# A change to a kernel

A Trainium2 kernel in Tile for eight cores. Each change is traced through the code before it is run; then its result is given, and at the end why.

## The inputs

From the reference program:

~~~python
kernel_name = 'mk_flamingo_gated_d1_seqx_r8_7691e2'
~~~

The reference program's inputs, by name, type and shape, before any split over the cores:

~~~text
x: bfloat16 [8, 56, 128]
ctx_1024: bfloat16 [8, 1500, 128]
g_xattn: bfloat16 [1]
g_ffn: bfloat16 [1]
L0_xattn_w_q: bfloat16 [128, 128]
L0_xattn_w_k: bfloat16 [128, 128]
L0_xattn_w_v: bfloat16 [128, 128]
L0_xattn_w_o: bfloat16 [128, 128]
L0_ffn_gate_w: bfloat16 [8, 128]
L0_ffn_gate_up_w: bfloat16 [8, 1024, 128]
L0_ffn_down_w: bfloat16 [8, 128, 512]
~~~

## The kernel

This version passes the check below.

~~~python
import math
import ml_dtypes
import numpy as np
from concourse import mybir
BF = mybir.dt.bfloat16
F32 = mybir.dt.float32
ACTF = mybir.ActivationFunctionType
ALU = mybir.AluOpType
T, S, D, H, HD = 56, 1500, 128, 16, 8
E, F = 8, 512
KT, KS = 12, 125
EPS = 1e-5
def input_shard_spec():
    sh = ("core_a", "core_b", "hbm")
    return {"x": (sh, None, None), "ctx_1024": (sh, None, None)}
def kernel(tc, ins, outs):
    nc = tc.nc
    x_in, ctx_in = ins["x"], ins["ctx_1024"]
    out = outs[0]
    j = np.arange(128)
    mask8 = ((j[:, None] // 8) % 8 == np.arange(8)[None, :]).astype(np.float32)
    mask4 = ((j[:, None] // 8) % 4 == np.arange(4)[None, :]).astype(np.float32)
    constf = nc.inline_tensor(np.concatenate([mask8, mask4, np.eye(128, dtype=np.float32)], axis=1), name="constf")
    constb = nc.inline_tensor(np.eye(128, dtype=np.float32).astype(ml_dtypes.bfloat16), name="constb")
    with (
        tc.sbuf_pool(name="sb", bufs=1) as sb,
        tc.sbuf_pool(name="wk", bufs=4) as wk,
        tc.psum_pool(name="ps", bufs=3) as ps,
        tc.psum_pool(name="pa", bufs=1) as pa,
    ):
        x_t = sb.tile([T, D], BF, name="x_t")
        nc.scalar.dma_start(out=x_t[:], in_=x_in[0])
        wq_t = sb.tile([128, 128], BF, name="wq_t")
        nc.scalar.dma_start(out=wq_t[:], in_=ins["L0_xattn_w_q"][:, :])
        idb = sb.tile([128, 128], BF, name="idb")
        nc.gpsimd.dma_start(out=idb[:], in_=constb[:])
        cf = sb.tile([128, 140], F32, name="cf")
        nc.gpsimd.dma_start(out=cf[:], in_=constf[:])
        wk_t = sb.tile([128, 128], BF, name="wk_t")
        nc.scalar.dma_start(out=wk_t[:], in_=ins["L0_xattn_w_k"][:, :])
        wv_t = sb.tile([128, 128], BF, name="wv_t")
        nc.gpsimd.dma_start(out=wv_t[:], in_=ins["L0_xattn_w_v"][:, :])
        wo_t = sb.tile([128, 128], BF, name="wo_t")
        nc.gpsimd.dma_start(out=wo_t[:], in_=ins["L0_xattn_w_o"][:, :])
        gw_t = sb.tile([E, 128], BF, name="gw_t")
        nc.gpsimd.dma_start(out=gw_t[:], in_=ins["L0_ffn_gate_w"][:, :])
        g_t = sb.tile([T, 2], BF, name="g_t")
        nc.gpsimd.dma_start(out=g_t[:, 0:1], in_=ins["g_xattn"][:].partition_broadcast(T))
        nc.gpsimd.dma_start(out=g_t[:, 1:2], in_=ins["g_ffn"][:].partition_broadcast(T))
        ctxT = sb.tile([128, 1536], BF, name="ctxT")
        ctxT2 = sb.tile([128, 16], BF, name="ctxT2")
        nc.sync.dma_start_transpose(out=ctxT[:, 0:1488], in_=ctx_in[0, 0:1488, :])
        nc.sync.dma_start_transpose(out=ctxT2[:, :], in_=ctx_in[0, 1484:1500, :])
        guT = sb.tile([128, E * 2 * F], BF, name="guT")
        gu_flat = ins["L0_ffn_gate_up_w"][:, :, :].rearrange("e f h -> (e f) h")
        for i in range(4):
            nc.sync.dma_start_transpose(out=guT[:, i * 2048:(i + 1) * 2048], in_=gu_flat[i * 2048:(i + 1) * 2048, :])
        dnT = sb.tile([128, 4, E * 128], BF, name="dnT")
        dn_flat = ins["L0_ffn_down_w"][:, :, :].rearrange("e h f -> (e h) f")
        for i in range(2):
            nc.sync.dma_start_transpose(out=dnT[:, :, i * 512:(i + 1) * 512], in_=dn_flat[i * 512:(i + 1) * 512, :])
        m8 = cf[:, 0:8]
        m4 = cf[:, 8:12]
        idf = cf[:, 12:140]
        ones = sb.tile([128, 128], BF, name="ones")
        nc.gpsimd.memset(ones[:], 1.0)
        eps_t = sb.tile([T, 1], F32, name="eps_t")
        nc.gpsimd.memset(eps_t[:], -0.5)
        tg = sb.tile([T, 2], F32, name="tg")
        nc.scalar.activation(tg[:], g_t[:], ACTF.Tanh)
        def layernorm(dst, src, nm):
            st = wk.tile([T, 6], F32, name="st" + nm)
            mv = wk.tile([T, 2], F32, name="mv" + nm)
            ve = wk.tile([T, 1], F32, name="ve" + nm)
            rs = wk.tile([T, 1], F32, name="rs" + nm)
            nc.vector.bn_stats(out=st[:], in_=src)
            nc.vector.bn_aggr(out=mv[:], in_=st[:])
            nc.vector.tensor_scalar_add(out=ve[:], in0=mv[:, 1:2], scalar1=EPS)
            nc.gpsimd.tensor_tensor(out=rs[:], in0=ve[:], in1=eps_t[:], op=ALU.pow)
            nc.vector.tensor_scalar(out=dst, in0=src, scalar1=mv[:, 0:1], scalar2=rs[:], op0=ALU.subtract, op1=ALU.mult)
        def transpose_in(w, rows, name):
            p = ps.tile([128, 128], BF, tag="s", name="tp" + name)
            nc.tensor.transpose(p[:, 0:rows], w, idb[0:rows, 0:rows])
            o = sb.tile([128, rows], BF, name="o" + name)
            nc.vector.tensor_copy(o[:], p[:, 0:rows])
            return o
        wqT = transpose_in(wq_t[:], 128, "wqT")
        wkT = transpose_in(wk_t[:], 128, "wkT")
        xn = sb.tile([T, D], BF, name="xn")
        layernorm(xn[:], x_t[:], "1")
        xnT = transpose_in(xn[:], T, "xnT")
        q_ps = ps.tile([128, 2, 512], F32, tag="s", name="q_ps")
        nc.tensor.matmul(q_ps[:, 0, 0:T], lhsT=wqT[:], rhs=xnT[:], start=True, stop=True)
        qbd = sb.tile([128, 8, T], BF, name="qbd")
        nc.vector.scalar_tensor_tensor(
            out=qbd[:], in0=q_ps[:, 0:1, 0:T].broadcast_to([128, 8, T]), scalar=1.0 / math.sqrt(HD),
            in1=m8.unsqueeze(2).broadcast_to([128, 8, T]), op0=ALU.mult, op1=ALU.mult)
        wvT = transpose_in(wv_t[:], 128, "wvT")
        nc.vector.tensor_copy(ctxT[:, 1488:1500], ctxT2[:, 4:16])
        kT = sb.tile([128, 1536], BF, name="kT")
        vv = sb.tile([128, KT, 128], BF, name="vv")
        for c in range(3):
            kp = ps.tile([128, 2, 512], F32, tag="s", name="kp")
            nc.tensor.matmul(kp[:, 0, 0:500], lhsT=wkT[:], rhs=ctxT[:, c * 500:(c + 1) * 500], start=True, stop=True)
            nc.vector.tensor_copy(kT[:, c * 500:(c + 1) * 500], kp[:, 0, 0:500])
            vp = ps.tile([128, 2, 512], F32, tag="s", name="vp")
            for i in range(4):
                k = c * 4 + i
                nc.tensor.matmul(vp[0:KS, 0, i * 128:(i + 1) * 128], lhsT=ctxT[:, k * KS:(k + 1) * KS], rhs=wvT[:], start=True, stop=True)
            nc.vector.tensor_copy(vv[0:KS, c * 4:(c + 1) * 4, :], vp[0:KS, 0, :].rearrange("p (a b) -> p a b", a=4))
        acc = pa.tile([128, 512], F32, name="acc")
        qb = qbd[:].rearrange("p a b -> p (a b)")
        def scores(k):
            s = ps.tile([128, 2, 512], F32, tag="s", name="s")
            for r in range(2):
                nc.tensor.matmul(s[0:KS, r, 0:448], lhsT=kT[64 * r:64 * r + 64, k * KS:(k + 1) * KS], rhs=qb[64 * r:64 * r + 64, :], start=True, stop=True)
            return s
        def expo(s):
            p = wk.tile([128, 2, 448], BF, tag="p", name="p")
            nc.scalar.activation(p[0:KS], s[0:KS, :, 0:448], ACTF.Exp)
            return p
        def attnv(k, p):
            pf = p[:].rearrange("p a b -> p (a b)")
            for w in range(2):
                for g in range(4):
                    lhs = vv[0:KS, k, 32 * g:32 * g + 32] if w == 0 else ones[0:KS, 0:32]
                    nc.tensor.matmul(acc[32 * g:32 * g + 32, w * 224:(w + 1) * 224], lhsT=lhs, rhs=pf[0:KS, 224 * g:224 * (g + 1)],
                                     start=(k == 0 and w == 0), stop=(k == KT - 1), skip_group_check=True, tile_position=(0, 32 * g))
        for k in range(KT):
            attnv(k, expo(scores(k)))
        woT = transpose_in(wo_t[:], 128, "woT")
        gwT_p = ps.tile([128, 128], BF, tag="s", name="gwT_p")
        nc.tensor.transpose(gwT_p[:, 0:E], gw_t[:], idb[0:E, 0:E])
        gwT = sb.tile([128, E], F32, name="gwT")
        nc.vector.tensor_copy(gwT[:], gwT_p[:, 0:E])
        rinv = sb.tile([128, 224], F32, name="rinv")
        nc.vector.reciprocal(rinv[:], acc[:, 224:448])
        om = sb.tile([128, 4, T], F32, name="om")
        nc.vector.tensor_tensor(out=om[:], in0=acc[:, 0:224].rearrange("p (a b) -> p a b", a=4), in1=m4.unsqueeze(2).broadcast_to([128, 4, T]), op=ALU.mult)
        on = sb.tile([128, 4, T], BF, name="on")
        nc.vector.tensor_tensor(out=on[:], in0=om[:], in1=rinv[:].rearrange("p (a b) -> p a b", a=4), op=ALU.mult)
        wo_ps = pa.tile([128, 512], F32, tag="acc", name="wo_ps")
        for hh in range(4):
            nc.tensor.matmul(wo_ps[0:T, 0:128], lhsT=on[:, hh, :], rhs=woT[:], start=(hh == 0), stop=(hh == 3))
        x1 = sb.tile([T, D], F32, name="x1")
        nc.vector.scalar_tensor_tensor(out=x1[:], in0=wo_ps[0:T, 0:128], scalar=tg[:, 0:1], in1=x_t[:], op0=ALU.mult, op1=ALU.add)
        xn2 = sb.tile([T, D], F32, name="xn2")
        layernorm(xn2[:], x1[:], "2")
        t2 = ps.tile([128, 128], F32, tag="s", name="t2")
        nc.tensor.transpose(t2[:, 0:T], xn2[:], idf[0:T, 0:T])
        x2b = sb.tile([128, T], BF, name="x2b")
        nc.vector.tensor_copy(x2b[:], t2[:, 0:T])
        x2f = sb.tile([128, T], F32, name="x2f")
        nc.scalar.copy(x2f[:], t2[:, 0:T])
        lg = pa.tile([128, 512], F32, tag="misc", name="lg")
        nc.tensor.matmul(lg[0:T, 0:E], lhsT=x2f[:], rhs=gwT[:], start=True, stop=True)
        lgs = sb.tile([T, E], F32, name="lgs")
        nc.vector.tensor_copy(lgs[:], lg[0:T, 0:E])
        mx = sb.tile([T, 8], F32, name="mx")
        nc.vector.max(out=mx[:], in_=lgs[:])
        dl = sb.tile([T, 1], F32, name="dl")
        nc.vector.tensor_tensor(out=dl[:], in0=mx[:, 0:1], in1=mx[:, 1:2], op=ALU.subtract)
        th = sb.tile([T, 1], F32, name="th")
        nc.scalar.activation(th[:], dl[:], ACTF.Tanh, scale=0.5)
        w1 = sb.tile([T, 1], F32, name="w1")
        nc.vector.tensor_scalar(out=w1[:], in0=th[:], scalar1=0.5, scalar2=0.5, op0=ALU.mult, op1=ALU.add)
        w2 = sb.tile([T, 1], F32, name="w2")
        nc.vector.tensor_scalar(out=w2[:], in0=th[:], scalar1=-0.5, scalar2=0.5, op0=ALU.mult, op1=ALU.add)
        c2 = sb.tile([T, E], F32, name="c2")
        nc.vector.tensor_scalar(out=c2[:], in0=lgs[:], scalar1=mx[:, 1:2], scalar2=w2[:], op0=ALU.is_equal, op1=ALU.mult)
        c1 = sb.tile([T, E], F32, name="c1")
        nc.vector.tensor_scalar(out=c1[:], in0=lgs[:], scalar1=mx[:, 0:1], scalar2=w1[:], op0=ALU.is_equal, op1=ALU.mult)
        cc = sb.tile([T, E], F32, name="cc")
        nc.vector.tensor_tensor(out=cc[:], in0=c1[:], in1=c2[:], op=ALU.add)
        dg = sb.tile([T, E, T], BF, name="dg")
        nc.vector.tensor_tensor(out=dg[:], in0=cc[:].unsqueeze(2).broadcast_to([T, E, T]),
                                in1=idf[0:T, 0:T].unsqueeze(1).broadcast_to([T, E, T]), op=ALU.mult)
        cb = pa.tile([128, 512], F32, tag="misc", name="cb")
        nc.tensor.matmul(cb[:, 0:448], lhsT=ones[0:T, :], rhs=dg[:].rearrange("p a b -> p (a b)"), start=True, stop=True)
        xs = sb.tile([128, E, T], BF, name="xs")
        nc.vector.tensor_tensor(out=xs[:], in0=cb[:, 0:448].rearrange("p (a b) -> p a b", a=E),
                                in1=x2b[:].unsqueeze(1).broadcast_to([128, E, T]), op=ALU.mult)
        y_ps = pa.tile([128, 512], F32, tag="acc", name="y_ps")
        for ep in range(4):
            gp = ps.tile([128, 2, 512], F32, tag="s", name="gp")
            for half in range(2):
                for ei in range(2):
                    e = ep * 2 + ei
                    for fc in range(4):
                        col = e * 1024 + half * 512 + fc * 128
                        dst = gp[:, half, (ei * 4 + fc) * T:(ei * 4 + fc + 1) * T]
                        rhs = x2b[:] if half == 0 else xs[:, e, :]
                        nc.tensor.matmul(dst, lhsT=guT[:, col:col + 128], rhs=rhs, start=True, stop=True)
            gl = wk.tile([128, 448], F32, tag="gl", name="gl")
            nc.scalar.activation(gl[:], gp[:, 0, 0:448], ACTF.Gelu)
            h = wk.tile([128, 8, T], BF, tag="h", name="h")
            nc.vector.tensor_tensor(out=h[:].rearrange("p a b -> p (a b)"), in0=gp[:, 1, 0:448], in1=gl[:], op=ALU.mult)
            for ei in range(2):
                e = ep * 2 + ei
                for fc in range(4):
                    nc.tensor.matmul(y_ps[0:T, 0:128], lhsT=h[:, ei * 4 + fc, :], rhs=dnT[:, fc, e * 128:(e + 1) * 128],
                                     start=(ep == 0 and ei == 0 and fc == 0), stop=(ep == 3 and ei == 1 and fc == 3))
        yo = sb.tile([T, D], BF, name="yo")
        nc.vector.scalar_tensor_tensor(out=yo[:], in0=y_ps[0:T, 0:128], scalar=tg[:, 1:2], in1=x1[:], op0=ALU.mult, op1=ALU.add)
        every = sb.tile([T, 8, D], BF, name="every")
        with tc.collective(replica_groups=[list(range(8))], shared_outs=[every[:]], sems=1) as cc_:
            (recv,) = cc_.sems
            inc = cc_.remote_dma_broadcast_einops(every[:], yo[:], remote_sem=recv, repeat="R p f -> S p R f")
            cc_.wait_inc(recv, inc, acquire=[every[:]])
        nc.sync.dma_start(out=out[:, :, :].rearrange("r p f -> p r f"), in_=every[:])
~~~

## The check

Each version is built for the chip and then run in the instruction-level simulator with its race detector on. The run must end, and the outputs must be finite and agree with the reference within bounds. A version can fail by a data race, a semaphore race, a deadlock, NaN or inf, wrong values, a read of memory that it has not written, or a refusal by the build. The simulator fills memory that was never written with NaN and refuses most reads of bytes that still belong to an earlier tile. Tile gives a tile its slot at its first write; tiles of one tag take their slots in the order in which the code first writes them, while other ready work may be reordered; a deadlock over slots is found when the kernel is built.

## Change 1, to the kernel above

~~~diff
--- before.py
+++ after.py
@@ -1,15 +1,18 @@
 import math
-import ml_dtypes
-import numpy as np
 from concourse import mybir
 BF = mybir.dt.bfloat16
 F32 = mybir.dt.float32
 ACTF = mybir.ActivationFunctionType
 ALU = mybir.AluOpType
+ENG = mybir.EngineType
 T, S, D, H, HD = 56, 1500, 128, 16, 8
 E, F = 8, 512
-KT, KS = 12, 125
+TP = 64
+KS = 128
+KT = 12
+ROWS = [min(KS, S - k * KS) for k in range(KT)]
 EPS = 1e-5
+BANK = 2048
 def input_shard_spec():
     sh = ("core_a", "core_b", "hbm")
     return {"x": (sh, None, None), "ctx_1024": (sh, None, None)}
@@ -17,194 +20,335 @@
     nc = tc.nc
     x_in, ctx_in = ins["x"], ins["ctx_1024"]
     out = outs[0]
-    j = np.arange(128)
-    mask8 = ((j[:, None] // 8) % 8 == np.arange(8)[None, :]).astype(np.float32)
-    mask4 = ((j[:, None] // 8) % 4 == np.arange(4)[None, :]).astype(np.float32)
-    constf = nc.inline_tensor(np.concatenate([mask8, mask4, np.eye(128, dtype=np.float32)], axis=1), name="constf")
-    constb = nc.inline_tensor(np.eye(128, dtype=np.float32).astype(ml_dtypes.bfloat16), name="constb")
+    pe, ve, ac, gp = nc.tensor, nc.vector, nc.scalar, nc.gpsimd
     with (
         tc.sbuf_pool(name="sb", bufs=1) as sb,
-        tc.sbuf_pool(name="wk", bufs=4) as wk,
-        tc.psum_pool(name="ps", bufs=3) as ps,
-        tc.psum_pool(name="pa", bufs=1) as pa,
+        tc.psum_pool(name="ps", bufs=1) as ps,
     ):
-        x_t = sb.tile([T, D], BF, name="x_t")
-        nc.scalar.dma_start(out=x_t[:], in_=x_in[0])
-        wq_t = sb.tile([128, 128], BF, name="wq_t")
-        nc.scalar.dma_start(out=wq_t[:], in_=ins["L0_xattn_w_q"][:, :])
-        idb = sb.tile([128, 128], BF, name="idb")
-        nc.gpsimd.dma_start(out=idb[:], in_=constb[:])
-        cf = sb.tile([128, 140], F32, name="cf")
-        nc.gpsimd.dma_start(out=cf[:], in_=constf[:])
-        wk_t = sb.tile([128, 128], BF, name="wk_t")
-        nc.scalar.dma_start(out=wk_t[:], in_=ins["L0_xattn_w_k"][:, :])
-        wv_t = sb.tile([128, 128], BF, name="wv_t")
-        nc.gpsimd.dma_start(out=wv_t[:], in_=ins["L0_xattn_w_v"][:, :])
-        wo_t = sb.tile([128, 128], BF, name="wo_t")
-        nc.gpsimd.dma_start(out=wo_t[:], in_=ins["L0_xattn_w_o"][:, :])
-        gw_t = sb.tile([E, 128], BF, name="gw_t")
-        nc.gpsimd.dma_start(out=gw_t[:], in_=ins["L0_ffn_gate_w"][:, :])
-        g_t = sb.tile([T, 2], BF, name="g_t")
-        nc.gpsimd.dma_start(out=g_t[:, 0:1], in_=ins["g_xattn"][:].partition_broadcast(T))
-        nc.gpsimd.dma_start(out=g_t[:, 1:2], in_=ins["g_ffn"][:].partition_broadcast(T))
-        ctxT = sb.tile([128, 1536], BF, name="ctxT")
-        ctxT2 = sb.tile([128, 16], BF, name="ctxT2")
-        nc.sync.dma_start_transpose(out=ctxT[:, 0:1488], in_=ctx_in[0, 0:1488, :])
-        nc.sync.dma_start_transpose(out=ctxT2[:, :], in_=ctx_in[0, 1484:1500, :])
-        guT = sb.tile([128, E * 2 * F], BF, name="guT")
-        gu_flat = ins["L0_ffn_gate_up_w"][:, :, :].rearrange("e f h -> (e f) h")
-        for i in range(4):
-            nc.sync.dma_start_transpose(out=guT[:, i * 2048:(i + 1) * 2048], in_=gu_flat[i * 2048:(i + 1) * 2048, :])
-        dnT = sb.tile([128, 4, E * 128], BF, name="dnT")
-        dn_flat = ins["L0_ffn_down_w"][:, :, :].rearrange("e h f -> (e h) f")
-        for i in range(2):
-            nc.sync.dma_start_transpose(out=dnT[:, :, i * 512:(i + 1) * 512], in_=dn_flat[i * 512:(i + 1) * 512, :])
-        m8 = cf[:, 0:8]
-        m4 = cf[:, 8:12]
-        idf = cf[:, 12:140]
-        ones = sb.tile([128, 128], BF, name="ones")
-        nc.gpsimd.memset(ones[:], 1.0)
-        eps_t = sb.tile([T, 1], F32, name="eps_t")
-        nc.gpsimd.memset(eps_t[:], -0.5)
-        tg = sb.tile([T, 2], F32, name="tg")
-        nc.scalar.activation(tg[:], g_t[:], ACTF.Tanh)
-        def layernorm(dst, src, nm):
-            st = wk.tile([T, 6], F32, name="st" + nm)
-            mv = wk.tile([T, 2], F32, name="mv" + nm)
-            ve = wk.tile([T, 1], F32, name="ve" + nm)
-            rs = wk.tile([T, 1], F32, name="rs" + nm)
-            nc.vector.bn_stats(out=st[:], in_=src)
-            nc.vector.bn_aggr(out=mv[:], in_=st[:])
-            nc.vector.tensor_scalar_add(out=ve[:], in0=mv[:, 1:2], scalar1=EPS)
-            nc.gpsimd.tensor_tensor(out=rs[:], in0=ve[:], in1=eps_t[:], op=ALU.pow)
-            nc.vector.tensor_scalar(out=dst, in0=src, scalar1=mv[:, 0:1], scalar2=rs[:], op0=ALU.subtract, op1=ALU.mult)
-        def transpose_in(w, rows, name):
-            p = ps.tile([128, 128], BF, tag="s", name="tp" + name)
-            nc.tensor.transpose(p[:, 0:rows], w, idb[0:rows, 0:rows])
-            o = sb.tile([128, rows], BF, name="o" + name)
-            nc.vector.tensor_copy(o[:], p[:, 0:rows])
-            return o
-        wqT = transpose_in(wq_t[:], 128, "wqT")
-        wkT = transpose_in(wk_t[:], 128, "wkT")
-        xn = sb.tile([T, D], BF, name="xn")
-        layernorm(xn[:], x_t[:], "1")
-        xnT = transpose_in(xn[:], T, "xnT")
-        q_ps = ps.tile([128, 2, 512], F32, tag="s", name="q_ps")
-        nc.tensor.matmul(q_ps[:, 0, 0:T], lhsT=wqT[:], rhs=xnT[:], start=True, stop=True)
-        qbd = sb.tile([128, 8, T], BF, name="qbd")
-        nc.vector.scalar_tensor_tensor(
-            out=qbd[:], in0=q_ps[:, 0:1, 0:T].broadcast_to([128, 8, T]), scalar=1.0 / math.sqrt(HD),
-            in1=m8.unsqueeze(2).broadcast_to([128, 8, T]), op0=ALU.mult, op1=ALU.mult)
-        wvT = transpose_in(wv_t[:], 128, "wvT")
-        nc.vector.tensor_copy(ctxT[:, 1488:1500], ctxT2[:, 4:16])
-        kT = sb.tile([128, 1536], BF, name="kT")
-        vv = sb.tile([128, KT, 128], BF, name="vv")
-        for c in range(3):
-            kp = ps.tile([128, 2, 512], F32, tag="s", name="kp")
-            nc.tensor.matmul(kp[:, 0, 0:500], lhsT=wkT[:], rhs=ctxT[:, c * 500:(c + 1) * 500], start=True, stop=True)
-            nc.vector.tensor_copy(kT[:, c * 500:(c + 1) * 500], kp[:, 0, 0:500])
-            vp = ps.tile([128, 2, 512], F32, tag="s", name="vp")
-            for i in range(4):
-                k = c * 4 + i
-                nc.tensor.matmul(vp[0:KS, 0, i * 128:(i + 1) * 128], lhsT=ctxT[:, k * KS:(k + 1) * KS], rhs=wvT[:], start=True, stop=True)
-            nc.vector.tensor_copy(vv[0:KS, c * 4:(c + 1) * 4, :], vp[0:KS, 0, :].rearrange("p (a b) -> p a b", a=4))
-        acc = pa.tile([128, 512], F32, name="acc")
-        qb = qbd[:].rearrange("p a b -> p (a b)")
-        def scores(k):
-            s = ps.tile([128, 2, 512], F32, tag="s", name="s")
+        def bank(name, b, n=1, dt=F32):
+            per = 512 if dt == F32 else 1024
+            shape = [128, per] if n == 1 else [128, n, per]
+            return ps.tile(shape, dt, name=name, offset=b * BANK)
+        def sbt(shape, dt, name):
+            return sb.tile(shape, dt, name=name)
+        with tc.manual_schedule(engines={ENG.PE, ENG.Activation, ENG.DVE, ENG.Pool, ENG.SP}):
+            ac.preload_act_table_set("natural_log_exp_and_others")
+            x_t = sbt([T, D], BF, "x_t")
+            nc.sync.dma_start(out=x_t[:], in_=x_in[0])
+            ctxT = sbt([128, 1536], BF, "ctxT")
+            nc.sync.dma_start_transpose(out=ctxT[:, 0:512], in_=ctx_in[0, 0:512, :])
+            nc.sync.dma_start_transpose(out=ctxT[:, 512:1488], in_=ctx_in[0, 512:1488, :])
+            ctxT2 = sbt([128, 16], BF, "ctxT2")
+            nc.sync.dma_start_transpose(out=ctxT2[:, :], in_=ctx_in[0, 1484:1500, :])
+            wq_t = sbt([128, 128], BF, "wq_t")
+            ac.dma_start(out=wq_t[:], in_=ins["L0_xattn_w_q"][:, :])
+            wk_t = sbt([128, 128], BF, "wk_t")
+            ac.dma_start(out=wk_t[:], in_=ins["L0_xattn_w_k"][:, :])
+            onesb = sbt([128, 128], BF, "onesb")
+            gp.memset(onesb[:], 1.0)
+            idb = sbt([128, 128], BF, "idb")
+            gp.affine_select(out=idb[:], in_=onesb[:], pattern=[[-1, 128]], compare_op=ALU.is_equal, fill=0.0, base=0, channel_multiplier=1)
+            wv_t = sbt([128, 128], BF, "wv_t")
+            gp.dma_start(out=wv_t[:], in_=ins["L0_xattn_w_v"][:, :])
+            m16 = sbt([128, H, T], BF, "m16")
+            m16a = sbt([128, H, T], BF, "m16a")
+            ve.memset(m16a[:], 1.0)
+            wrm = sbt([128, 512], BF, "wrm")
+            ve.memset(wrm[:], 0.5)
+            gp.affine_select(out=m16[:], in_=m16a[:], pattern=[[-8, H], [0, T]], compare_op=ALU.is_ge, fill=0.0, base=0, channel_multiplier=1)
+            gp.affine_select(out=m16[:], in_=m16[:], pattern=[[8, H], [0, T]], compare_op=ALU.is_ge, fill=0.0, base=7, channel_multiplier=-1)
+            g_t = sbt([128, 2], BF, "g_t")
+            gp.dma_start(out=g_t[:, 0:1], in_=ins["g_xattn"][:].partition_broadcast(128))
+            gp.dma_start(out=g_t[:, 1:2], in_=ins["g_ffn"][:].partition_broadcast(128))
+            wo_t = sbt([128, 128], BF, "wo_t")
+            gp.dma_start(out=wo_t[:], in_=ins["L0_xattn_w_o"][:, :])
+            gw_t = sbt([E, 128], BF, "gw_t")
+            gp.dma_start(out=gw_t[:], in_=ins["L0_ffn_gate_w"][:, :])
+            vv = sbt([128, KT, 8, 17], BF, "vv")
+            gp.memset(vv[:, :, :, 16:17], 1.0)
+            pbuf = [sbt([128, H, TP], BF, f"pbuf{i}") for i in range(3)]
+            for i in range(3):
+                gp.memset(pbuf[i][:, :, T:TP], 1.0)
+            onesd = sbt([128, 128], F32, "onesd")
+            gp.memset(onesd[:], 1.0 / D)
+            idf = sbt([128, 128], F32, "idf")
+            gp.tensor_copy(idf[:], idb[:])
+            pm = sbt([128, 2], F32, "pm")
+            gp.memset(pm[:], 1.0)
+            ccb = sbt([128, E], BF, "ccb")
+            gp.memset(ccb[:], 0.0)
+            guT = sbt([128, E * 2 * F], BF, "guT")
+            gu_flat = ins["L0_ffn_gate_up_w"][:, :, :].rearrange("e f h -> (e f) h")
+            for i in range(4):
+                nc.sync.dma_start_transpose(out=guT[:, i * 2048:(i + 1) * 2048], in_=gu_flat[i * 2048:(i + 1) * 2048, :])
+            dnT = sbt([128, 4, E * 128], BF, "dnT")
+            dn_flat = ins["L0_ffn_down_w"][:, :, :].rearrange("e h f -> (e h) f")
+            for i in range(2):
+                nc.sync.dma_start_transpose(out=dnT[:, :, i * 512:(i + 1) * 512], in_=dn_flat[i * 512:(i + 1) * 512, :])
+            nwarm = [0]
+            def warm(b, n, cols=512):
+                for _ in range(n):
+                    w = ps.tile([128, 512], F32, name=f"warm{nwarm[0]}", offset=b * BANK)
+                    nwarm[0] += 1
+                    pe.matmul(w[:, 0:cols], lhsT=wrm[:, 0:128], rhs=wrm[:, 0:cols], start=True, stop=True)
+            def mm(o, l, r, start=True, stop=True, **kw):
+                pe.matmul(o, lhsT=l, rhs=r, start=start, stop=stop, **kw)
+            warm(7, 5)
+            t_wq = bank("t_wq", 0, dt=BF)
+            pe.transpose(t_wq[:, 0:128], wq_t[:], idb[:])
+            t_wk = bank("t_wk", 1, dt=BF)
+            pe.transpose(t_wk[:, 0:128], wk_t[:], idb[:])
+            st = sbt([T, 6], F32, "st")
+            mv = sbt([T, 2], F32, "mv")
+            lnv = sbt([T, 1], F32, "lnv")
+            rs = sbt([T, 1], F32, "rs")
+            ve.bn_stats(out=st[:], in_=x_t[:])
+            ve.bn_aggr(out=mv[:], in_=st[:])
+            epsb = sbt([128, 1], F32, "epsb")
+            ve.memset(epsb[:], EPS)
+            ac.activation(lnv[:], mv[:, 1:2], ACTF.Ln, bias=epsb[0:T, :])
+            ac.activation(rs[:], lnv[:], ACTF.Exp, scale=-0.5)
+            wqT = sbt([128, 128], BF, "wqT")
+            ve.tensor_copy(wqT[:], t_wq[:, 0:128])
+            wkT = sbt([128, 128], BF, "wkT")
+            ve.tensor_copy(wkT[:], t_wk[:, 0:128])
+            xn = sbt([T, D], BF, "xn")
+            ve.tensor_scalar(out=xn[:], in0=x_t[:], scalar1=mv[:, 0:1], scalar2=rs[:], op0=ALU.subtract, op1=ALU.mult)
+            warm(7, 1)
+            t_xn = bank("t_xn", 2, dt=BF)
+            pe.transpose(t_xn[:, 0:T], xn[:], idb[0:T, 0:T])
+            xnT = sbt([128, T], BF, "xnT")
+            ve.tensor_copy(xnT[:], t_xn[:, 0:T])
+            kT = sbt([128, 1536], BF, "kT")
+            def kproj(c, b):
+                n = min(512, S - c * 512)
+                kp = bank(f"kp{c}", b)
+                mm(kp[:, 0:n], wkT[:], ctxT[:, c * 512:c * 512 + n])
+                return kp, n
+            kp0, _ = kproj(0, 5)
+            ac.copy(kT[:, 0:512], kp0[:, :])
+            q_ps = bank("q_ps", 3)
+            mm(q_ps[:, 0:T], wqT[:], xnT[:])
+            qs = sbt([128, T], BF, "qs")
+            ve.tensor_scalar_mul(out=qs[:], in0=q_ps[:, 0:T], scalar1=1.0 / math.sqrt(HD))
+            qbd = sbt([128, H, T], BF, "qbd")
             for r in range(2):
-                nc.tensor.matmul(s[0:KS, r, 0:448], lhsT=kT[64 * r:64 * r + 64, k * KS:(k + 1) * KS], rhs=qb[64 * r:64 * r + 64, :], start=True, stop=True)
-            return s
-        def expo(s):
-            p = wk.tile([128, 2, 448], BF, tag="p", name="p")
-            nc.scalar.activation(p[0:KS], s[0:KS, :, 0:448], ACTF.Exp)
-            return p
-        def attnv(k, p):
-            pf = p[:].rearrange("p a b -> p (a b)")
-            for w in range(2):
-                for g in range(4):
-                    lhs = vv[0:KS, k, 32 * g:32 * g + 32] if w == 0 else ones[0:KS, 0:32]
-                    nc.tensor.matmul(acc[32 * g:32 * g + 32, w * 224:(w + 1) * 224], lhsT=lhs, rhs=pf[0:KS, 224 * g:224 * (g + 1)],
-                                     start=(k == 0 and w == 0), stop=(k == KT - 1), skip_group_check=True, tile_position=(0, 32 * g))
-        for k in range(KT):
-            attnv(k, expo(scores(k)))
-        woT = transpose_in(wo_t[:], 128, "woT")
-        gwT_p = ps.tile([128, 128], BF, tag="s", name="gwT_p")
-        nc.tensor.transpose(gwT_p[:, 0:E], gw_t[:], idb[0:E, 0:E])
-        gwT = sb.tile([128, E], F32, name="gwT")
-        nc.vector.tensor_copy(gwT[:], gwT_p[:, 0:E])
-        rinv = sb.tile([128, 224], F32, name="rinv")
-        nc.vector.reciprocal(rinv[:], acc[:, 224:448])
-        om = sb.tile([128, 4, T], F32, name="om")
-        nc.vector.tensor_tensor(out=om[:], in0=acc[:, 0:224].rearrange("p (a b) -> p a b", a=4), in1=m4.unsqueeze(2).broadcast_to([128, 4, T]), op=ALU.mult)
-        on = sb.tile([128, 4, T], BF, name="on")
-        nc.vector.tensor_tensor(out=on[:], in0=om[:], in1=rinv[:].rearrange("p (a b) -> p a b", a=4), op=ALU.mult)
-        wo_ps = pa.tile([128, 512], F32, tag="acc", name="wo_ps")
-        for hh in range(4):
-            nc.tensor.matmul(wo_ps[0:T, 0:128], lhsT=on[:, hh, :], rhs=woT[:], start=(hh == 0), stop=(hh == 3))
-        x1 = sb.tile([T, D], F32, name="x1")
-        nc.vector.scalar_tensor_tensor(out=x1[:], in0=wo_ps[0:T, 0:128], scalar=tg[:, 0:1], in1=x_t[:], op0=ALU.mult, op1=ALU.add)
-        xn2 = sb.tile([T, D], F32, name="xn2")
-        layernorm(xn2[:], x1[:], "2")
-        t2 = ps.tile([128, 128], F32, tag="s", name="t2")
-        nc.tensor.transpose(t2[:, 0:T], xn2[:], idf[0:T, 0:T])
-        x2b = sb.tile([128, T], BF, name="x2b")
-        nc.vector.tensor_copy(x2b[:], t2[:, 0:T])
-        x2f = sb.tile([128, T], F32, name="x2f")
-        nc.scalar.copy(x2f[:], t2[:, 0:T])
-        lg = pa.tile([128, 512], F32, tag="misc", name="lg")
-        nc.tensor.matmul(lg[0:T, 0:E], lhsT=x2f[:], rhs=gwT[:], start=True, stop=True)
-        lgs = sb.tile([T, E], F32, name="lgs")
-        nc.vector.tensor_copy(lgs[:], lg[0:T, 0:E])
-        mx = sb.tile([T, 8], F32, name="mx")
-        nc.vector.max(out=mx[:], in_=lgs[:])
-        dl = sb.tile([T, 1], F32, name="dl")
-        nc.vector.tensor_tensor(out=dl[:], in0=mx[:, 0:1], in1=mx[:, 1:2], op=ALU.subtract)
-        th = sb.tile([T, 1], F32, name="th")
-        nc.scalar.activation(th[:], dl[:], ACTF.Tanh, scale=0.5)
-        w1 = sb.tile([T, 1], F32, name="w1")
-        nc.vector.tensor_scalar(out=w1[:], in0=th[:], scalar1=0.5, scalar2=0.5, op0=ALU.mult, op1=ALU.add)
-        w2 = sb.tile([T, 1], F32, name="w2")
-        nc.vector.tensor_scalar(out=w2[:], in0=th[:], scalar1=-0.5, scalar2=0.5, op0=ALU.mult, op1=ALU.add)
-        c2 = sb.tile([T, E], F32, name="c2")
-        nc.vector.tensor_scalar(out=c2[:], in0=lgs[:], scalar1=mx[:, 1:2], scalar2=w2[:], op0=ALU.is_equal, op1=ALU.mult)
-        c1 = sb.tile([T, E], F32, name="c1")
-        nc.vector.tensor_scalar(out=c1[:], in0=lgs[:], scalar1=mx[:, 0:1], scalar2=w1[:], op0=ALU.is_equal, op1=ALU.mult)
-        cc = sb.tile([T, E], F32, name="cc")
-        nc.vector.tensor_tensor(out=cc[:], in0=c1[:], in1=c2[:], op=ALU.add)
-        dg = sb.tile([T, E, T], BF, name="dg")
-        nc.vector.tensor_tensor(out=dg[:], in0=cc[:].unsqueeze(2).broadcast_to([T, E, T]),
-                                in1=idf[0:T, 0:T].unsqueeze(1).broadcast_to([T, E, T]), op=ALU.mult)
-        cb = pa.tile([128, 512], F32, tag="misc", name="cb")
-        nc.tensor.matmul(cb[:, 0:448], lhsT=ones[0:T, :], rhs=dg[:].rearrange("p a b -> p (a b)"), start=True, stop=True)
-        xs = sb.tile([128, E, T], BF, name="xs")
-        nc.vector.tensor_tensor(out=xs[:], in0=cb[:, 0:448].rearrange("p (a b) -> p a b", a=E),
-                                in1=x2b[:].unsqueeze(1).broadcast_to([128, E, T]), op=ALU.mult)
-        y_ps = pa.tile([128, 512], F32, tag="acc", name="y_ps")
-        for ep in range(4):
-            gp = ps.tile([128, 2, 512], F32, tag="s", name="gp")
-            for half in range(2):
+                ve.tensor_tensor(out=qbd[:, 8 * r:8 * r + 8, :], in0=qs[:].unsqueeze(1).broadcast_to([128, 8, T]),
+                                 in1=m16[:, 8 * r:8 * r + 8, :], op=ALU.mult)
+            qb = qbd[:].rearrange("p a b -> p (a b)")
+            def scores(k):
+                s = bank(f"s{k}", 2 * (k % 3), 2)
+                n = ROWS[k]
+                for r in range(2):
+                    mm(s[0:n, r, 0:448], kT[:, k * KS:k * KS + n], qb[:, 448 * r:448 * (r + 1)])
+                return s
+            def expo(k, s, halves=False):
+                n = ROWS[k]
+                p = pbuf[k % 3]
+                if halves:
+                    for r in range(2):
+                        ac.activation(p[0:n, 8 * r:8 * r + 8, 0:T], s[0:n, r, 0:448].rearrange("p (a b) -> p a b", a=8), ACTF.Exp)
+                else:
+                    ac.activation(p[0:n].rearrange("p (r a) b -> p r a b", r=2)[:, :, :, 0:T],
+                                  s[0:n, :, 0:448].rearrange("p r (a b) -> p r a b", a=8), ACTF.Exp)
+            def vproj(c, b):
+                vp = bank(f"vp{c}", b)
+                for i in range(4):
+                    k = 4 * c + i
+                    mm(vp[0:ROWS[k], i * 128:(i + 1) * 128], ctxT[:, k * KS:k * KS + ROWS[k]], wvT[:])
+                return vp
+            def vevac(c, vp):
+                def cp(r, a, b_):
+                    ve.tensor_copy(vv[0:r, 4 * c + a:4 * c + b_, :, 0:16], vp[0:r, a * 128:b_ * 128].rearrange("p (k c d) -> p k c d", k=b_ - a, d=16))
+                if c < 2:
+                    cp(128, 0, 4)
+                else:
+                    cp(128, 0, 3)
+                    cp(ROWS[11], 3, 4)
+            acc = bank("acc", 6)
+            def attnv(k):
+                n = ROWS[k]
+                p = pbuf[k % 3]
+                for c in range(8):
+                    mm(acc[:, c * 17:(c + 1) * 17], p[0:n, 2 * c:2 * c + 2, :].rearrange("p a b -> p (a b)"), vv[0:n, k, c, :],
+                       start=(k == 0 and c == 0), stop=(k == KT - 1), skip_group_check=True)
+            st_ = {}
+            st_[0] = scores(0)
+            expo(0, st_[0], True)
+            t_wv = bank("t_wv", 7, dt=BF)
+            pe.transpose(t_wv[:, 0:128], wv_t[:], idb[:])
+            wvT = sbt([128, 128], BF, "wvT")
+            ve.tensor_copy(wvT[:], t_wv[:, 0:128])
+            st_[1] = scores(1)
+            expo(1, st_[1])
+            vp0 = vproj(0, 7)
+            vevac(0, vp0)
+            st_[2] = scores(2)
+            expo(2, st_[2])
+            attnv(0)
+            ve.tensor_copy(ctxT[:, 1488:1500], ctxT2[:, 4:16])
+            st_[3] = scores(3)
+            expo(3, st_[3])
+            kp1, _ = kproj(1, 7)
+            ve.tensor_copy(kT[:, 512:1024], kp1[:, :])
+            eg = sbt([128, 2], F32, "eg")
+            ac.activation(eg[:], g_t[:], ACTF.Exp, scale=2.0)
+            eg1 = sbt([128, 2], F32, "eg1")
+            tg = sbt([128, 2], F32, "tg")
+            attnv(1)
+            st_[4] = scores(4)
+            expo(4, st_[4])
+            vp1 = vproj(1, 7)
+            vevac(1, vp1)
+            attnv(2)
+            st_[5] = scores(5)
+            expo(5, st_[5])
+            kp2, n2 = kproj(2, 7)
+            ve.tensor_copy(kT[:, 1024:1500], kp2[:, 0:n2])
+            attnv(3)
+            st_[6] = scores(6)
+            expo(6, st_[6])
+            vp2 = vproj(2, 7)
+            vevac(2, vp2)
+            attnv(4)
+            st_[7] = scores(7)
+            expo(7, st_[7])
+            ve.tensor_scalar_add(out=eg1[:], in0=eg[:], scalar1=1.0)
+            ve.reciprocal(tg[:], eg1[:])
+            ve.tensor_scalar(out=tg[:], in0=tg[:], scalar1=-2.0, scalar2=1.0, op0=ALU.mult, op1=ALU.add)
+            t_wo = bank("t_wo", 7, dt=BF)
+            pe.transpose(t_wo[:, 0:128], wo_t[:], idb[:])
+            hm = sbt([128, 2], F32, "hm")
+            m16s = m16[:, :, 0:1].rearrange("p (c h) one -> p h (c one)", h=2)
+            ve.reduce_sum(out=hm[:], in_=m16s, axis=mybir.AxisListType.X)
+            wos = sbt([128, 1], F32, "wos")
+            ve.reduce_sum(out=wos[:], in_=t_wo[:, 0:128], axis=mybir.AxisListType.X)
+            ve.tensor_scalar_mul(out=wos[:], in0=wos[:], scalar1=1.0 / D)
+            woN = sbt([128, 2, 128], BF, "woN")
+            woC = sbt([128, 2, 128], BF, "woC")
+            for hh in range(2):
+                ve.tensor_scalar_mul(out=woN[:, hh, :], in0=t_wo[:, 0:128], scalar1=hm[:, hh:hh + 1])
+                ve.tensor_scalar(out=woC[:, hh, :], in0=t_wo[:, 0:128], scalar1=wos[:], scalar2=hm[:, hh:hh + 1], op0=ALU.subtract, op1=ALU.mult)
+            attnv(5)
+            st_[8] = scores(8)
+            expo(8, st_[8])
+            xc = sbt([T, D], F32, "xc")
+            ve.tensor_scalar_sub(out=xc[:], in0=x_t[:], scalar1=mv[:, 0:1])
+            t_xc = bank("t_xc", 7)
+            pe.transpose(t_xc[:, 0:T], xc[:], idf[0:T, 0:T])
+            xcT = sbt([128, T], F32, "xcT")
+            ve.tensor_copy(xcT[:], t_xc[:, 0:T])
+            attnv(6)
+            st_[9] = scores(9)
+            expo(9, st_[9])
+            t_gw = bank("t_gw", 7, dt=BF)
+            pe.transpose(t_gw[:, 0:E], gw_t[:], idb[0:E, 0:E])
+            gwT = sbt([128, E], F32, "gwT")
+            ve.tensor_copy(gwT[:], t_gw[:, 0:E])
+            attnv(7)
+            st_[10] = scores(10)
+            expo(10, st_[10])
+            attnv(8)
+            st_[11] = scores(11)
+            expo(11, st_[11])
+            attnv(9)
+            attnv(10)
+            warm(0, 2)
+            attnv(11)
+            accv = acc[:, 0:136].rearrange("p (c d) -> p c d", c=8)
+            ri = sbt([128, 8], F32, "ri")
+            ve.reciprocal(ri[:], accv[:, :, 16])
+            on = sbt([128, 8, 16], BF, "on")
+            ve.tensor_tensor(out=on[:], in0=accv[:, :, 0:16], in1=ri[:].unsqueeze(2).broadcast_to([128, 8, 16]), op=ALU.mult)
+            warm(0, 2)
+            t_on = bank("t_on", 1, dt=BF)
+            pe.transpose(t_on[:, 0:128], on[:].rearrange("p a b -> p (a b)"), idb[:])
+            onT = sbt([128, 128], BF, "onT")
+            ve.tensor_copy(onT[:], t_on[:, 0:128])
+            warm(0, 1)
+            oc = bank("oc", 2)
+            for hh in range(2):
+                mm(oc[:, 0:T], woC[:, hh, :], onT[:, hh * TP:hh * TP + T], start=(hh == 0), stop=(hh == 1))
+            x1c = sbt([128, T], F32, "x1c")
+            ve.scalar_tensor_tensor(out=x1c[:], in0=oc[:, 0:T], scalar=tg[:, 0:1], in1=xcT[:], op0=ALU.mult, op1=ALU.add)
+            sq = sbt([128, T], F32, "sq")
+            ve.tensor_tensor(out=sq[:], in0=x1c[:], in1=x1c[:], op=ALU.mult)
+            onat = bank("onat", 3)
+            for hh in range(2):
+                mm(onat[0:T, 0:128], onT[:, hh * TP:hh * TP + T], woN[:, hh, :], start=(hh == 0), stop=(hh == 1))
+            vb = bank("vb", 4)
+            mm(vb[:, 0:T], onesd[:], sq[:])
+            lg = bank("lg", 5)
+            mm(lg[0:T, 0:E], x1c[:], gwT[:])
+            vt = bank("vt", 7)
+            mm(vt[0:T, 0:1], sq[:], onesd[:, 0:1])
+            lb = sbt([128, T], F32, "lb")
+            ac.activation(lb[:], vb[:, 0:T], ACTF.Ln, bias=epsb[:])
+            lt = sbt([T, 1], F32, "lt")
+            ac.activation(lt[:], vt[0:T, 0:1], ACTF.Ln, bias=epsb[0:T, :])
+            rb = sbt([128, T], F32, "rb")
+            ac.activation(rb[:], lb[:], ACTF.Exp, scale=-0.5)
+            rt = sbt([T, 1], F32, "rt")
+            ac.activation(rt[:], lt[:], ACTF.Exp, scale=-0.5)
+            mx = sbt([T, 8], F32, "mx")
+            ve.max(out=mx[:], in_=lg[0:T, 0:E])
+            dl = sbt([T, 1], F32, "dl")
+            ve.tensor_tensor(out=dl[:], in0=mx[:, 1:2], in1=mx[:, 0:1], op=ALU.subtract)
+            ex = sbt([T, 1], F32, "ex")
+            ac.activation(ex[:], dl[:], ACTF.Exp, scale=rt[:])
+            x2b = sbt([128, T], BF, "x2b")
+            ve.tensor_tensor(out=x2b[:], in0=x1c[:], in1=rb[:], op=ALU.mult)
+            s1 = sbt([T, E], F32, "s1")
+            ve.tensor_scalar(out=s1[:], in0=lg[0:T, 0:E], scalar1=mx[:, 0:1], scalar2=None, op0=ALU.is_ge)
+            p1 = sbt([T, E], F32, "p1")
+            ve.scalar_tensor_tensor(out=p1[:], in0=lg[0:T, 0:E], scalar=mx[:, 1:2], in1=s1[:], op0=ALU.is_ge, op1=ALU.subtract)
+            p2 = sbt([T, E], F32, "p2")
+            ve.tensor_tensor(out=p2[:], in0=s1[:], in1=p1[:], op=ALU.subtract)
+            den = sbt([T, 1], F32, "den")
+            ve.tensor_scalar_add(out=den[:], in0=ex[:], scalar1=1.0)
+            w1 = sbt([T, 1], F32, "w1")
+            ve.reciprocal(w1[:], den[:])
+            ve.scalar_tensor_tensor(out=ccb[0:T, :], in0=p2[:], scalar=w1[:], in1=p1[:], op0=ALU.mult, op1=ALU.add)
+            x1 = sbt([T, D], F32, "x1")
+            ve.scalar_tensor_tensor(out=x1[:], in0=onat[0:T, 0:128], scalar=tg[0:T, 0:1], in1=x_t[:], op0=ALU.mult, op1=ALU.add)
+            warm(6, 4)
+            G, U = [], []
+            for i in range(4):
+                G.append(bank(f"G{i}", i))
+            cb = bank("cb", 7)
+            def ffn_mm(dst, i, half, rhs):
                 for ei in range(2):
-                    e = ep * 2 + ei
+                    e = 2 * i + ei
                     for fc in range(4):
                         col = e * 1024 + half * 512 + fc * 128
-                        dst = gp[:, half, (ei * 4 + fc) * T:(ei * 4 + fc + 1) * T]
-                        rhs = x2b[:] if half == 0 else xs[:, e, :]
-                        nc.tensor.matmul(dst, lhsT=guT[:, col:col + 128], rhs=rhs, start=True, stop=True)
-            gl = wk.tile([128, 448], F32, tag="gl", name="gl")
-            nc.scalar.activation(gl[:], gp[:, 0, 0:448], ACTF.Gelu)
-            h = wk.tile([128, 8, T], BF, tag="h", name="h")
-            nc.vector.tensor_tensor(out=h[:].rearrange("p a b -> p (a b)"), in0=gp[:, 1, 0:448], in1=gl[:], op=ALU.mult)
-            for ei in range(2):
-                e = ep * 2 + ei
-                for fc in range(4):
-                    nc.tensor.matmul(y_ps[0:T, 0:128], lhsT=h[:, ei * 4 + fc, :], rhs=dnT[:, fc, e * 128:(e + 1) * 128],
-                                     start=(ep == 0 and ei == 0 and fc == 0), stop=(ep == 3 and ei == 1 and fc == 3))
-        yo = sb.tile([T, D], BF, name="yo")
-        nc.vector.scalar_tensor_tensor(out=yo[:], in0=y_ps[0:T, 0:128], scalar=tg[:, 1:2], in1=x1[:], op0=ALU.mult, op1=ALU.add)
-        every = sb.tile([T, 8, D], BF, name="every")
-        with tc.collective(replica_groups=[list(range(8))], shared_outs=[every[:]], sems=1) as cc_:
-            (recv,) = cc_.sems
-            inc = cc_.remote_dma_broadcast_einops(every[:], yo[:], remote_sem=recv, repeat="R p f -> S p R f")
-            cc_.wait_inc(recv, inc, acquire=[every[:]])
-        nc.sync.dma_start(out=out[:, :, :].rearrange("r p f -> p r f"), in_=every[:])
+                        mm(dst[:, (ei * 4 + fc) * T:(ei * 4 + fc + 1) * T], guT[:, col:col + 128], rhs(e))
+            gl = [sbt([128, 448], BF, f"gl{i}") for i in range(4)]
+            for i in range(4):
+                ffn_mm(G[i], i, 0, lambda e: x2b[:])
+                ac.activation(gl[i][:], G[i][:, 0:448], ACTF.Gelu)
+            for e in range(E):
+                mm(cb[:, e * T:(e + 1) * T], ccb[:, e:e + 1].broadcast_to([128, 128]), idb[:, 0:T])
+            xs = sbt([128, E, T], BF, "xs")
+            for r in range(2):
+                ve.tensor_tensor(out=xs[:, 4 * r:4 * r + 4, :], in0=cb[:, 224 * r:224 * r + 224].rearrange("p (a b) -> p a b", a=4),
+                                 in1=x2b[:].unsqueeze(1).broadcast_to([128, 4, T]), op=ALU.mult)
+            hb = [sbt([128, 8, T], BF, f"hb{i}") for i in range(4)]
+            for i in range(4):
+                u = bank(f"U{i}", [4, 5, 6, 7][i])
+                ffn_mm(u, i, 1, lambda e: xs[:, e, :])
+                ve.tensor_tensor(out=hb[i][:].rearrange("p a b -> p (a b)"), in0=u[:, 0:448], in1=gl[i][:], op=ALU.mult)
+            y_ps = bank("y_ps", 0)
+            for i in range(4):
+                for ei in range(2):
+                    e = 2 * i + ei
+                    for fc in range(4):
+                        mm(y_ps[0:T, 0:128], hb[i][:, ei * 4 + fc, :], dnT[:, fc, e * 128:(e + 1) * 128],
+                           start=(e == 0 and fc == 0), stop=(e == E - 1 and fc == 3))
+            yo = sbt([T, D], BF, "yo")
+            ve.scalar_tensor_tensor(out=yo[:], in0=y_ps[0:T, 0:128], scalar=tg[0:T, 1:2], in1=x1[:], op0=ALU.mult, op1=ALU.add)
+            every = sbt([T, 8, D], BF, "every")
+            with tc.collective(replica_groups=[list(range(8))], shared_outs=[every[:]], sems=1) as cc_:
+                (recv,) = cc_.sems
+                inc = cc_.remote_dma_broadcast_einops(every[:], yo[:], remote_sem=recv, repeat="R p f -> S p R f")
+                cc_.wait_inc(recv, inc, acquire=[every[:]])
+            nc.sync.dma_start(out=out[:, :, :].rearrange("r p f -> p r f"), in_=every[:])
~~~

### Trace

1. Hunks, in order.
- Imports and constants: numpy and inline tensors go; `KS = 128`, `ROWS` (eleven 128s and 1500-1408 = 92), `TP = 64`, `BANK = 2048` arrive.
- Pools: `wk` and `pa` go; every PSUM tile has an explicit bank through `offset=b * BANK`.
- `tc.manual_schedule(...)` over five engines wraps the body.
- Setup: `idb`, `m16`, `idf`, `onesd`, `vv` ones columns, `pbuf` padding and `ccb` zeros are built on chip.
- Attention: masked queries for 16 heads, full 128-row contraction, probabilities as stationary operand, `acc` in bank 6 with 17 columns per head pair.
- Output projection, second layernorm and routing: centred weights, transposed residual, rsqrt by Ln and Exp.
- FFN: banks 0-3 for G, 7 for `cb`, 4-7 for U, 0 for `y_ps`. The collective stays.

2. Masks. `idb` keeps 1 where p-j = 0. `m16` keeps p-8h >= 0, then 7-p+8h >= 0: exactly p in 8h..8h+7. The source `m16a` is set by `ve.memset` as the first DVE instruction, so Pool's wait on it can end. The second select runs in place on the same partitions, so each Q7 core reads its own output.

3. Is every context column written before it is read? Transposes fill 0:512, 512:1488 (976 rows, 61 blocks of 16) and `ctxT2` from rows 1484:1500. `ctxT2[:, 4:16]` is rows 1488..1499, copied to `ctxT[:, 1488:1500]`. That copy precedes `kproj(2, 7)` (columns 1024:1500) and `vproj(2, 7)` in program order. Block k=11 takes 1408:1500, so nothing past 1500 is touched.

4. `kT` by trip: `scores(0..3)` read 0:512 after `ac.copy(kT[:, 0:512], ...)`. `scores(4)` reads 512:640 after the `kp1` copy; `scores(8)` reads 1024:1152 after `kp2`; `scores(11)` reads 1408:1500. All writers come earlier in the code.

5. `vv`: `vevac(0)` precedes `attnv(0)`, `vevac(1)` precedes `attnv(4)`, `vevac(2)` precedes `attnv(8)`. Rows 92:128 of k=11 are never written in columns 0:16, but `vv[0:n, k, c, :]` has n = 92. Column 16 comes from the Pool memset. No NaN enters.

6. `pbuf` rotation. `expo(3)` overwrites `pbuf[0]` after `attnv(0)` in code; `expo(4)` after `attnv(1)`; `expo(11)` after `attnv(8)`. Columns T:TP stay 1.0, and are in `attnv`'s stationary operand, giving finite spare rows 56..63 and 120..127. So `ve.reciprocal(ri[:], accv[:, :, 16])` reads positive sums on all 128 rows.

7. Does `acc` accumulate correctly with one start flag? `start=(k == 0 and c == 0)` clears bank 6 on all four quadrants. The Trainium skill's PSUM page says later matmuls then overwrite where the bit is clear and add where it is set: c=1..7 at k=0 overwrite their own 17 columns, then k=1..11 add. Nobody else uses bank 6 until `warm(6, 4)`, after `on` has read it in code.

8. Banks, as a manual order on PE could lock. `s0` banks 0,1 follow `t_wq`, `t_wk`, read by DVE. `s1` banks 2,3 follow `t_xn`, `q_ps`. `s2` banks 4,5 follow `kp0`, read by ACT. `s3` needs only `expo(0)`. Bank 7 runs warm, `t_wv`, `vp0`, `kp1`, `vp1`, `kp2`, `vp2`, `t_wo`, `t_xc`, `t_gw`, `vt`, `cb`, U3; each reader stands in code before the next writer, `xs` before U3 included. `warm(0, 2)` before `attnv(11)` uses `s9`'s bank, needing only `expo(9)`. Later `t_on`, `oc`, `onat`, `vb`, `lg` take 1 to 5; G takes 0..3 after `x1` reads `onat`; U0 follows `lb`'s read of `vb`; `y_ps` takes 0 after Gelu of G0. Every edge goes forward in code, so no cycle.

9. Could engines wait backwards? ACT's `eg` needs a Pool-issued DMA that follows selects needing only a DVE memset. DVE's `eg1` needs `eg`, issued before `expo(4)`. ACT's `ex` needs `dl` and `rt`; DVE reaches `dl` before `x2b`, whose `rb` is earlier on ACT. No loop.

10. Head algebra. Row h*64+t of `acc` for pair c carries head 2c+h against 16 value columns, of which eight belong to it. After `t_on`, partition is (c,d) and column (h,t). `hm[p,h]` sums `m16[p,2c+h]` over c: one exactly when p's head has parity h. Thus `woN` and `woC` drop the wrong half, and the two-trip accumulation restores the projection.

11. Centring. `wos` is the mean over outputs per input row, so `oc` has zero mean up to bf16 rounding of `woC`; `xcT` is x minus its row mean. Hence `onesd` times `sq` is the variance, and `x2b = x1c*rb` is the normalised row. `tg` = 1-2/(exp(2g)+1) is tanh. `woC` rounding adds about one bf16 step, which might in a close case flip a routing choice.

12. Routing: logits lack the positive factor rt, which leaves order alone and is restored by `scale=rt[:]`. Top expert: s1=1, p1=0, p2=1 gives w1. Second: s1=0, p1=1, p2=-1 gives 1-w1. Others are 0. `ccb` rows 56..127 are zero by memset, so the K=128 broadcast matmul with `idb[:, 0:T]` returns `ccb[t,e]` on every partition.

13. Operand legality. No Pool instruction names PSUM. `xs`, `p1`, `on`, `x1` each have one PSUM tensor input. Bf16 PSUM writes are transposes with even counts (128, 56, 8). N is at most 512, `s` rows each stay in one bank. `ve.max` has eight elements. `reduce_sum` outputs are F32. The view `"p (c h) one -> p h (c one)"` merges a strided c with a unit dimension: one step of 112 describes it, though the builder's acceptance is not shown.

14. Activation tables: the preload names a set that has Ln and Exp; Gelu needs another, and the ScalarE page says the back end places loads. Transposes all issue from SP; their results are consumed by the attention and the FFN before `yo`, so they have landed before the remote write that reads `yo`.

15. Weighing. No unwritten read, backward wait or wrong index was found. Remaining risks are builder acceptance of the manual schedule, offsets and the merged view, and a routing flip. The riskiest new access is the shared-bank `acc` with a single start, closed by `start=(k == 0 and c == 0)` and in-order PE writes. Forecast: the version should pass.

Verdict before the run: it passes the check (chance of passing: 75 in 100).

### Result

The version passed the check.

## Why change 1 passed

A near version deadlocked:

~~~text
concourse.bass_interp.DeadlockException: Deadlock detected!
Tile G3_483 (needed by I-516, InstMatmult from kernel.py::95) is waiting for a slot of tag 'offset=6144 bytes=2048 bufs=1 align_bytes=32' of pool 'ps' (bufs=1); all of that tag's slots are held by onat_436.
If the tiles on a line above must be live at the same time, raise bufs= for their tag or give some of them another tag.
If tiles on the same bytes must be live at the same time, give one of them other bytes, for example with offset= or a larger ring window.
Core 0, ins I-517, InstMatmult from kernel.py::95 deadlocked waiting for instruction I-516, InstMatmult from kernel.py::95 to start in instruction I-517
[cut]
~~~

From that version to this one:

~~~diff
--- before.py
+++ after.py
@@ -310,4 +310,6 @@
             ve.reciprocal(w1[:], den[:])
             ve.scalar_tensor_tensor(out=ccb[0:T, :], in0=p2[:], scalar=w1[:], in1=p1[:], op0=ALU.mult, op1=ALU.add)
+            x1 = sbt([T, D], F32, "x1")
+            ve.scalar_tensor_tensor(out=x1[:], in0=onat[0:T, 0:128], scalar=tg[0:T, 0:1], in1=x_t[:], op0=ALU.mult, op1=ALU.add)
             warm(6, 4)
             G, U = [], []
@@ -331,6 +333,4 @@
                 ve.tensor_tensor(out=xs[:, 4 * r:4 * r + 4, :], in0=cb[:, 224 * r:224 * r + 224].rearrange("p (a b) -> p a b", a=4),
                                  in1=x2b[:].unsqueeze(1).broadcast_to([128, 4, T]), op=ALU.mult)
-            x1 = sbt([T, D], F32, "x1")
-            ve.scalar_tensor_tensor(out=x1[:], in0=onat[0:T, 0:128], scalar=tg[0:T, 0:1], in1=x_t[:], op0=ALU.mult, op1=ALU.add)
             hb = [sbt([128, 8, T], BF, f"hb{i}") for i in range(4)]
             for i in range(4):
~~~

The place most easily broken is bank 3. It holds `onat`, and then `G[3]` from `bank(f"G{i}", i)`. G3's first matmul needs the slot, so `onat` must have had its last reader. That reader is the `x1` instruction, `in0=onat[0:T, 0:128]`, on the Vector engine.

The manual schedule is read here as keeping each engine's instructions in written order; nothing printed states it, but the message shows I-517 held behind I-516 on PE. PE runs all four G groups, then the `cb` matmuls. The Vector engine's `xs` reads `cb`. In the near version `x1` stood after `xs`: G3 waits for `x1`, `x1` stands behind `xs`, `xs` waits for `cb`, and `cb` stands behind G3 on PE. That is a closed loop.

The message fits it: tile `G3_483`, needed by I-516, waits for the slot `offset=6144 bytes=2048 bufs=1`, held by `onat_436`, and 6144 is 3 × 2048, bank 3. I-517 then waits behind I-516 on PE. The message names the slot and its holder; the `x1`/`xs` order comes from the code.

This version writes `x1` right after `ccb` and before `xs`, so the Vector engine releases `onat` without needing anything PE does after G3. The deciding rule is the message's: a tile waits until its slot's holder is released. A deadlock found in the build puts nothing on a chip.

The trace in hindsight. Step 8 decided it: it walked the banks and closed with "Every edge goes forward in code", the property the near version lacked.

One false phrase, step 8: "G takes 0..3 after `x1` reads `onat`". Only G3, in bank 3, waits for `onat`; G0 to G2 follow the warm tile in bank 0, `t_on` in bank 1 and `oc` in bank 2.

Step 15 ranked `acc` and its single start as riskiest; the near version broke at bank 3 instead.

The pass settles step 13's doubt about the merged view and step 11's about a routing flip on the tested inputs. Step 14 covers this core's own send only; writes arriving from peers while transposes run are not settled for the chip.

To carry over. In a manually ordered schedule with fixed PSUM banks, check that the last reader of each bank's old tile stands, on its own engine, before any instruction that waits for work queued behind the bank's next writer.
